# A change to a kernel

A Trainium2 kernel in raw Bass. Each change is traced through the code before it is run; then its result is given, and at the end why.

## The inputs

From the reference program:

~~~python
kernel_name = 'mk_perceiver_d1_seqx_r4_6a655e'
~~~

The reference program's inputs, by name, type and shape:

~~~text
x: float32 [32, 64, 256]
ctx_1024: float32 [32, 1601, 256]
L0_attn_Wr: float32 [256, 256]
L0_attn_Wk: float32 [256, 256]
L0_attn_Wv: float32 [256, 256]
L0_attn_Ww: float32 [256, 256]
L0_attn_Wo: float32 [256, 256]
L0_ffn_gate_w: float32 [8, 256]
L0_ffn_w1: float32 [8, 704, 256]
L0_ffn_w2: float32 [8, 256, 704]
L0_ffn_w3: float32 [8, 704, 256]
L0_ffn_sw1: float32 [704, 256]
L0_ffn_sw2: float32 [256, 704]
L0_ffn_sw3: float32 [704, 256]
~~~

## The kernel

This version passes the check below. Parts that the changes do not touch are left out, as marked.

~~~python
from contextlib import ExitStack
import numpy as np
import concourse.bass as bass
from concourse import mybir
F32 = mybir.dt.float32
F16 = mybir.dt.float16
I32 = mybir.dt.int32
U32 = mybir.dt.uint32
ALU = mybir.AluOpType
ACT = mybir.ActivationFunctionType
AX = mybir.AxisListType
P = 128
B, T, D = 32, 64, 256
N = 1601
KC = D // P
TILES = B * T // P
SEGS = 8
L = -(-N // SEGS)
GB = P // SEGS
GROUPS = B // GB
STEPS = T + SEGS - 1
SLOTS = STEPS + 1
W = L + 1
BIG = 1e30
QC = 2 * L
QUARTERS = SEGS // 2
HC = 2 * QC
UNITS = QUARTERS * TILES
GUNITS = UNITS // GROUPS
GTILES = TILES // GROUPS
LOADS = 2 * TILES
CT = -(-N // P)
CTH = -(-CT // 2)
ROWS_RING = 5
HD = 16
CH = 512
CHUNKS = B * T // CH
CTILES = CH // P
E, HID = 8, 704
HH = HID // 2
HC3 = -(-HH // P)
FULL = HH // P
CB = 4
CODES = -(-STEPS // CB)
MOE_TILES = 2 * TILES + E - 1
EPS_LN = 1e-5
EPS_RMS = float(np.finfo(np.float32).eps)
BELOW = 1.0 - 2.0 ** -24
MID = N + 1
NONE = -16384.0
LW = L + 1
DISTS = 4
HALF_RSQRT_MAGIC = float(0x5F3759DF - 0x00800000)
QB = 32 // SEGS
LEFT = [lane + 1 if lane % SEGS < SEGS - 1 else lane - SEGS + 1 for lane in range(32)]
RIGHT = [lane - 1 if lane % SEGS else lane + SEGS - 1 for lane in range(32)]
FIRST_LANE = [lane // SEGS * SEGS + SEGS - 1 for lane in range(32)]
SPAN = SEGS * L
FAR_ROW = QB * SPAN
LANE_STEP = FAR_ROW - L
FAR_BASE = 31 * LANE_STEP + SPAN
FAR_SIZE = 103 * FAR_ROW
LN_INCS = 2 * CTILES + 1 + 6 + CTILES
STEP_INCS = 2 + 3 * (STEPS - 1)
GATE_OWN = 6 + 2 * CTILES + 1 + 2 + 3
LATENTS_AT = {6: 1, 13: 2, 20: 3}
SHAPED = 13
BACK_INCS = 1 + 3 * STEPS + (STEPS - T)
def bc(ap, n, at):
    ap = ap.unsqueeze(at)
    return ap.to_broadcast([n if k == at else s for k, s in enumerate(ap.shape)])
class Tally:
    def __init__(self):
        self.n = 0
    def __call__(self, by=1):
        self.n += by
        return self.n
def interleave(main, other, each):
    for n, _ in enumerate(main):
        for _ in range(each(n)):
            next(other, None)
    run(other)
def beside(main, other, each):
    for n, _ in enumerate(main):
        for _ in range(each(n)):
            next(other, None)
        yield
    yield from other
def together(*parts):
    parts = list(parts)
    while parts:
        for part in list(parts):
            try:
                next(part)
            except StopIteration:
                parts.remove(part)
        yield
def run(steps):
    for _ in steps:
        pass
def chain(*parts):
    for part in parts:
        yield from part
def unit_rows(u):
    return min(N, (u % QUARTERS + 1) * QC) - u % QUARTERS * QC
def pair_of(pair):
    return 2 * pair, 2 * pair + 1
def ctx_slot(n):
    return n % 4 if n < LOADS // GROUPS else n % 2
def ctx_value(n):
    half = LOADS // GROUPS
    use = n // 4 if n < half else half // 4 + (n - half) // 2
    return 32 * (use + 1)
def code_width(q):
    return min(CB, STEPS - q * CB)
def scan_value(g, step):
    return g * STEP_INCS + 2 + 3 * step
def code_value(g, q, done):
    return 5 * g * CODES + max(5 * q - 1, 0) + done
def codes_end(g, q):
    return 5 * g * CODES + min(5 * q + 9, 5 * CODES)
def dist_slot_value(u):
    return 32 * (u // DISTS + 1)
def rows_value(n):
    return sum(16 if m // 2 % 2 == 0 else 32 for m in range(n % ROWS_RING, n + 1, ROWS_RING))
def behind_second(n):
    if n < 6:
        return 0
    if n < 33:
        return min((n - 6) % 4, 1)
    if n < STEPS:
        return 1
    if n < STEPS + 21:
        return min((n - STEPS) % 3, 1)
    return 1 if n % 4 == 0 else 0
def shared_beside(n):
    return 1 if n % 5 in (1, 3) else 0
def half_chunks(n):
    return range(n % 2 * CTH, min(CT, (n % 2 + 1) * CTH))
def next_half(n):
    return [n + 2] if (n + 2) // (2 * GTILES) == n // (2 * GTILES) else []
def first_halves(pair):
    return [2 * pair, 2 * pair + 1] if pair % GTILES == 0 else []
def rec_order(others):
    yield from others
RUNS = [[("shared", t) for t in range(0, 4)], [("shared", t) for t in range(4, 8)],
        [("shared", t) for t in range(8, 12)], [("routed", t) for t in range(MOE_TILES)], [("shared", t) for t in range(12, 16)]]
FIRST = [sum(len(r) for r in RUNS[:n]) for n in range(len(RUNS))]
UNIT_OF = {unit: FIRST[n] + j for n, r in enumerate(RUNS) for j, unit in enumerate(r)}
def build(nc, x, ctx_nat, ctx_tr, wr_t, wk, wv_t, ww_t, wo_t, gate_t, w1_t, w3_t, w2_t, out):
    stack = ExitStack()
    with stack:
        sem = lambda name: stack.enter_context(nc.semaphore(name))
        psum = [stack.enter_context(nc.psum_tensor(f"bank{i}", [P, 512], F32)) for i in range(8)]
        latents2 = nc.dram_tensor("latents2", (B * T, D), F32).ap()
        kept_terms = nc.dram_tensor("kept_terms", (P, CT * P), F16).ap()
        spaced = nc.dram_tensor("spaced", (GB // QB * FAR_SIZE,), F32).ap()
        sorted_out = nc.dram_tensor("sorted_out", (MOE_TILES * P, D), F32).ap()
        cursor = [nc.sbuf_base + (-nc.sbuf_base) % 32]
        def place(name, free, dt=F32):
            size = int(np.prod(free)) * mybir.dt.size(dt)
            at = cursor[0]
            cursor[0] += size + (-size) % 32
            assert cursor[0] <= nc.sbuf_usable_end, (name, cursor[0], nc.sbuf_usable_end)
            return nc.alloc_sbuf_tensor_at(name, [P] + list(free), dt, offset=at)
        def zone(size):
            at = cursor[0]
            cursor[0] += size + (-size) % 32
            return at
        ident = place("ident", [P])
        ones = place("ones", [P])
        before = place("before", [P])
        blocks = place("blocks", [P])
        row2 = place("row2", [LW], F16)
        lane_i = place("lane_i", [1], I32)
        seg_i = place("seg_i", [1], I32)
# ... lines 177 to 183 left out
        lane_b, pick, own = place("lane_b", [1], I32), place("pick", [SEGS]), place("own", [GB], F16)
# ... lines 185 to 192 left out
        after = cursor[0]
# ... lines 194 to 206 left out
        TABLE = SLOTS * W * 4
        PATH = ROWS_RING * CTH * D * 4 + 3 * CTH * P * 4 + GB * T * 2 + CT * P * 2
        HALF_TILES = 2 * (2 * HH + HC3 * P) * 4
        table_at = [zone(max(TABLE, PATH + HALF_TILES)), zone(TABLE)]
        work_at = cursor[0]
        W_UP, W_DN = 2 * KC * HID * 4, 2 * HC3 * D * 4
        end_at = nc.sbuf_usable_end // 32 * 32
        kept_at = end_at - (W_UP + W_DN + 2 * KC * CH * 4)
        def at(offset):
            cursor[0] = offset
        at(lat_at)
        latT = place("latT", [KC, B * T])
        table, code = [], []
        for g in range(GROUPS):
            at(table_at[g])
            table.append(place(f"table{g}", [SLOTS, W]))
            at(table_at[g])
            code.append(place(f"code{g}", [SLOTS, 2 * W], F16))
        at(table_at[1])
        lat, latn = place("lat", [TILES, D]), [place(f"latn{i}", [CTILES, D]) for i in range(2)]
        more_ctxT = [place(f"ctxT{i}", [2, KC, HC]) for i in (2, 3)]
        assert cursor[0] <= table_at[1] + TABLE
        far = place("far", [SPAN])
        assert cursor[0] <= table_at[1] + TABLE
        at(table_at[1])
        made_terms = place("made_terms", [CT * P], F16)
        made_low, made_high = place("made_low", [CT * P]), place("made_high", [CT * P], F16)
        assert cursor[0] <= table_at[1] + TILES * D * 4
        at(work_at)
        col_min, least = place("col_min", [L]), place("least", [CB, LW])
        passes = [place(f"passes{i}", [CB, LW], F16) for i in range(2)]
        steps = [place(f"steps{i}", [CB, LW], F16) for i in range(2)]
        align_end = work_at + 6 * CB * L * 4 - 2624
        assert cursor[0] <= align_end
        ctxT = [place(f"ctxT{i}", [2, KC, HC]) for i in range(2)] + more_ctxT
        sq = [place(f"sq{i}", [2, KC, QC]) for i in range(2)]
        z = [place(f"z{i}", [QC]) for i in range(2)]
        root = [place(f"root{i}", [QC]) for i in range(2)]
        root2 = [place(f"root2{i}", [QC]) for i in range(2)]
        slope = [place(f"slope{i}", [QC]) for i in range(2)]
        dist = [place(f"dist{i}", [QC]) for i in range(DISTS)]
        at(table_at[0])
        rows_c = [place(f"rows_c{i}", [CTH, D]) for i in range(ROWS_RING)]
        on_path = [place(f"on_path{i}", [CTH, P]) for i in range(3)]
        path_terms, row_terms = place("path_terms", [GB, T], F16), place("row_terms", [CT * P], F16)
        assert cursor[0] <= table_at[0] + PATH
        at(table_at[0] + PATH)
        act_s = [place(f"act_s{i}", [HH]) for i in range(2)]
        hid = [place(f"hid{i}", [HH]) for i in range(2)]
        hidT = [place(f"hidT{i}", [HC3, P]) for i in range(2)]
# ... lines 257 to 297 left out
        built, set_up = sem("built"), sem("set_up")
# ... lines 299 to 302 left out
        cleared, squared, ctx_read, product = sem("cleared"), sem("squared"), sem("ctx_read"), sem("product")
        z_dve, z_act, rooted, refined = sem("z_dve"), sem("z_act"), sem("rooted"), sem("refined")
        slope_dve, slope_act, dist_done = sem("slope_dve"), sem("slope_act"), sem("dist_done")
        dist_out = [sem(f"dist_out{i}") for i in range(DISTS)]
        filled, padded, table_in = sem("filled"), sem("padded"), sem("table_in")
        step_done, coded, barred, back_done, termed, spread = (
            sem(n) for n in ("step_done", "coded", "barred", "back_done", "termed", "spread"))
        numbered, shaped, terms_kept, terms_in = sem("numbered"), sem("shaped"), sem("terms_kept"), sem("terms_in")
# ... lines 311 to 327 left out
        src_crossed, src_turned = sem("src_crossed"), sem("src_turned")
        upped, silued, hid_done, hid_crossed, hidT_act, hidT_dve, downed, y_done = (
            sem(n) for n in ("upped", "silued", "hid_done", "hid_crossed", "hidT_act", "hidT_dve", "downed", "y_done"))
        y_out = [sem(f"y_out{i}") for i in range(2)]
        back_in = [sem(f"back_in{t}") for t in range(TILES)]
        shared_added, result = sem("shared_added"), sem("result")
        BUILT = 18
        SET_UP = 12
        TABLE_IN = 16 * GTILES
        PADDED = 16 * 2 * GB
        x_tiles = x.rearrange("b t d -> (b t) d").rearrange("(n p) d -> p n d", p=P)
        out_tiles = out.rearrange("b t d -> (b t) d").rearrange("(n p) d -> p n d", p=P)
        counts, totals = psum[5][:, 0:TILES * E], psum[5][:, TILES * E:2 * TILES * E]
        places = psum[5][:, 2 * TILES * E:2 * TILES * E + MOE_TILES]
        def path_bank(n, part):
            return psum[2 + n % 2 * 4 + part]
        def shared_x(t, k):
            return h2T[t // CTILES % 2][:, k, t % CTILES * P:(t % CTILES + 1) * P]
        def gpsimd_program(e):
# ... lines 347 to 351 left out
            e.affine_select(out=ident[:, :], in_=ident[:, :], compare_op=ALU.not_equal, fill=1.0, base=0,
                            pattern=[[-1, P]], channel_multiplier=1).then_inc(built, 1)
            e.iota(lane_i[:, :], [[0, 1]], base=0, channel_multiplier=1).then_inc(built, 1)
            iota(row1[:, :], [[1, L]], 1, 0).then_inc(built, 1)
            iota(inject[:, :], [[1, STEPS]], 0, 0).then_inc(built, 1)
            iota(expert_io[:, :], [[1, GB]], 0, 0).then_inc(built, 1)
            e.memset(blocks[:, :], 1.0).then_inc(built, 1)
            e.wait_ge(built, 7)
# ... lines 360 to 367 left out
                            pattern=[[1, P]], channel_multiplier=-1).then_inc(built, 1)
            e.memset(ones[:, :], 1.0).then_inc(built, 1)
            e.memset(tiny[:, :], 1e-30).then_inc(built, 1)
            e.memset(magic[:, :], HALF_RSQRT_MAGIC).then_inc(built, 1)
            for i in range(2):
                e.memset(passes[i][:, :, L:LW], 0.0).then_inc(built, 1)
                e.memset(steps[i][:, :, L:LW], 0.0).then_inc(built, 1)
            def clear_table(g):
                tb = table[g]
                e.memset(tb[:, 0:2, :], BIG).then_inc(cleared, 1)
            e.memset(far[:, :], BIG).then_inc(filled, 1)
            e.memset(dist[QUARTERS - 1][:, N - (QUARTERS - 1) * QC:QC], BIG).then_inc(filled, 1)
            clear_table(0)
            e.wait_ge(bb_done, TILES)
            iota(made_low[:, :], [[2, CT * P]], 2 - MID, 0).then_inc(numbered, 1)
            e.wait_ge(lat_turned, 2 * CHUNKS)
            e.wait_ge(bb_done, TILES)
            e.wait_ge(product, GUNITS)
            e.wait_ge(dist_done, GUNITS)
            e.wait_ge(terms_kept, 16)
            e.wait_ge(padded, PADDED)
            clear_table(1)
            e.wait_ge(gate_own, GATE_OWN * CHUNKS)
# ... lines 391 to 394 left out
            def load_source(k):
                e.indirect_dma_start(
                    out=src[k % 3][:, :], out_offset=None, in_=latents2[:, :],
                    in_offset=bass.IndirectOffsetOnAxis(ap=order[:, k:k + 1], axis=0)).then_inc(src_in[k % 3], 16)
            e.wait_ge(order_known, 3)
            e.wait_ge(latents2_out, 16 * CHUNKS)
# ... lines 401 to 407 left out
            e.wait_ge(downed, 2 * UNIT_OF["routed", MOE_TILES - 1] + 2)
            for t in range(TILES):
                for k in range(2):
                    e.indirect_dma_start(
                        out=back[:, t, k, :], out_offset=None, in_=sorted_out[:, :],
                        in_offset=bass.IndirectOffsetOnAxis(ap=slot_i[:, t, k:k + 1], axis=0)).then_inc(back_in[t], 16)
        def vector_program(e):
            ln_n, gate_n, slot_n = Tally(), Tally(), Tally()
            e.wait_ge(built, BUILT)
            e.tensor_scalar(seg_i[:, :], lane_i[:, :], SEGS - 1, SEGS - 1, ALU.bitwise_and,
                            ALU.bitwise_xor).then_inc(set_up, 1)
            e.wait_ge(set_up, 1)
            e.tensor_copy(seg[:, :], seg_i[:, :]).then_inc(set_up, 1)
            e.wait_ge(set_up, 2)
            e.tensor_scalar(start[:, :], seg[:, :], 0.0, BIG, ALU.is_gt, ALU.mult).then_inc(set_up, 1)
            e.tensor_scalar(shift_rows[:, :], seg[:, :], float(L), -0.5 * MID, ALU.mult, ALU.add).then_inc(set_up, 1)
            e.tensor_scalar(inject[:, :], inject[:, :], seg[:, 0:1], None, ALU.subtract).then_inc(set_up, 1)
            e.tensor_scalar(last[:, :], seg[:, :], float(SEGS - 1), -20000.0, ALU.is_ge, ALU.mult).then_inc(set_up, 1)
            e.wait_ge(set_up, 6)
            e.tensor_scalar(row2[:, 0:L], row1[:, :], shift_rows[:, 0:1], 2.0, ALU.add, ALU.mult).then_inc(set_up, 1)
            e.tensor_scalar(inject[:, :], inject[:, :], float(T), 60000.0 + 2 * N - MID, ALU.is_ge, ALU.mult).then_inc(set_up, 1)
            e.wait_ge(set_up, 8)
            e.tensor_scalar(inject[:, :], inject[:, :], -60000.0, None, ALU.add).then_inc(set_up, 1)
            e.memset(row2[:, L:LW], 0.0).then_inc(set_up, 1)
            for i in range(2):
                e.tensor_scalar(passes[i][:, :, L:LW], passes[i][:, :, L:LW], last[:, 0:1], None, ALU.add).then_inc(set_up, 1)
            e.wait_ge(set_up, SET_UP)
            def layer_norm(n, from_, to):
                for t in range(CTILES):
# ... lines 437 to 468 left out
            def latents(c):
                e.wait_ge(lat_in[c], 16)
                if c >= 2:
                    e.wait_ge(lat_turned, 2 * (c - 1))
                yield from layer_norm(c, lat[:, c * CTILES:(c + 1) * CTILES, :], latn[c % 2])
                yield
            def distance_bias(u):
                pair, i, nq = u // QUARTERS, u % 2, unit_rows(u)
                e.wait_ge(product, u + 1)
                if u >= 2:
                    e.wait_ge(dist_done, u - 1)
                e.tensor_scalar(z[i][:, 0:nq], psum[u % 3][:, 0:nq], bb[:, pair:pair + 1], 0.0, ALU.add,
                                ALU.max).then_inc(z_dve, 1)
            def distance_refine(u):
                i, nq = u % 2, unit_rows(u)
                zi, sl = z[i][:, 0:nq], slope[i][:, 0:nq]
                e.wait_ge(rooted, 2 * (u + 1))
                e.tensor_tensor(zi, zi, root2[i][:, 0:nq], ALU.subtract).then_inc(refined, 1)
                if u < GUNITS:
                    e.tensor_scalar(sl.bitcast(I32), root2[i][:, 0:nq].bitcast(I32), -0.5, HALF_RSQRT_MAGIC, ALU.mult,
                                    ALU.add).then_inc(slope_dve, 1)
                    e.wait_ge(slope_dve, u + 1)
                else:
                    e.wait_ge(slope_act, u + 1 - GUNITS)
                e.wait_ge(refined, 2 * u + 1)
                e.tensor_tensor(zi, zi, sl, ALU.mult).then_inc(refined, 1)
            def distance_add(u):
                i, nq, slot = u % 2, unit_rows(u), u % DISTS
                e.wait_ge(refined, 2 * (u + 1))
                if u >= DISTS:
                    e.wait_ge(dist_out[slot], dist_slot_value(u - DISTS))
                elif slot == QUARTERS - 1:
                    e.wait_ge(filled, 2)
                e.tensor_tensor(dist[slot][:, 0:nq], root[i][:, 0:nq], z[i][:, 0:nq], ALU.add).then_inc(dist_done, 1)
            def distances(g):
                for u in range(g * GUNITS, (g + 1) * GUNITS):
                    if g == 0:
                        distance_bias(u)
                    if u > g * GUNITS:
                        distance_refine(u - 1)
                        distance_add(u - 1)
                    yield
                distance_refine(u)
                distance_add(u)
            def code_least(g, q):
                tb, k0, n = table[g], q * CB, code_width(q)
                e.scalar_tensor_tensor(least[:, 0:n, 0:L], tb[:, k0:k0 + n, 0:L], BELOW, tb[:, k0:k0 + n, 1:W], ALU.mult,
                                       ALU.min).then_inc(coded, 1)
            def code_passes(g, q):
                tb, k0, n, i = table[g], q * CB, code_width(q), q % 2
                e.wait_ge(coded, code_value(g, q, 1))
                e.tensor_tensor(passes[i][:, 0:n, 0:L], least[:, 0:n, 0:L], tb[:, k0 + 1:k0 + n + 1, 0:L],
                                ALU.is_ge).then_inc(coded, 1)
            def code_steps(g, q):
                tb, k0, n, i = table[g], q * CB, code_width(q), q % 2
                e.tensor_tensor(steps[i][:, 0:n, 0:L], least[:, 0:n, 0:L], tb[:, k0:k0 + n, 1:W],
                                ALU.is_lt).then_inc(coded, 1)
            def code_rows(g, q):
                n, i = code_width(q), q % 2
                e.wait_ge(coded, code_value(g, q, 3))
                e.tensor_tensor(steps[i][:, 0:n, :], bc(row2[:, :], n, 1), steps[i][:, 0:n, :],
                                ALU.subtract).then_inc(coded, 1)
            def code_final(g, q):
                k0, n, i = q * CB, code_width(q), q % 2
                e.wait_ge(coded, code_value(g, q, 4))
                e.wait_ge(barred, g * CODES + q + 1)
                e.tensor_tensor(code[g][:, k0:k0 + n, 0:LW], steps[i][:, 0:n, :], passes[i][:, 0:n, :],
                                ALU.add).then_inc(coded, 1)
# ... lines 537 to 550 left out
            def align(g):
                tb = table[g]
                e.wait_ge(table_in, TABLE_IN * (g + 1))
                for step in range(STEPS):
                    prev, cur = tb[:, step, :], tb[:, step + 1, :]
                    if step:
                        e.wait_ge(step_done, scan_value(g, step - 1))
                        e.stream_shuffle(cur[:, 0:1], prev[:, L:W], LEFT).then_inc(step_done, 1)
                    e.tensor_tensor(col_min[:, :], prev[:, 1:W], prev[:, 0:L], ALU.min).then_inc(step_done, 1)
                    code_piece(g, step)
                    first = start[:, 0:1] if step == 0 else cur[:, 0:1]
                    e.wait_ge(step_done, scan_value(g, step) - 1)
                    e.tensor_tensor_scan(cur[:, 1:W], col_min[:, :], cur[:, 1:W], first, ALU.min, ALU.add).then_inc(step_done, 1)
                    yield
                e.wait_ge(step_done, scan_value(g, STEPS - 1))
                for at in range(STEPS % CB, CB):
                    code_piece(g, STEPS // CB * CB + at)
# ... lines 568 to 573 left out
                done(g * BACK_INCS)
                e.memset(th[:, STEPS:SLOTS], float(2 * N - MID)).then_inc(back_done, 1)
                done()
                for step in range(STEPS - 1, -1, -1):
                    old, new = th[:, step + 1:step + 2], th[:, step:step + 1]
                    e.wait_ge(back_done, done.n)
                    e.stream_shuffle(beyond[:, L:LW], old, RIGHT).then_inc(back_done, 1)
                    e.tensor_scalar(beyond[:, 0:L], row2[:, 0:L], old, NONE, ALU.is_gt, ALU.mult).then_inc(back_done, 1)
                    if step == STEPS - 1:
# ... lines 583 to 588 left out
                        e.wait_ge(back_done, done.n)
                        e.tensor_tensor(new, new, inject[:, step:step + 1], ALU.max).then_inc(back_done, 1)
                        done()
                    yield
                assert done.n == BACK_INCS * (g + 1)
                e.wait_ge(back_done, done.n)
                path_features(g)
            def row_features():
                n = Tally()
                e.tensor_scalar(lane_b[:, :], lane_i[:, :], SEGS.bit_length() - 1, QB - 1, ALU.logical_shift_right,
                                ALU.bitwise_xor).then_inc(shaped, 1)
                e.tensor_scalar(pick[:, :], expert_io[:, 0:SEGS], seg[:, 0:1], None, ALU.is_equal).then_inc(shaped, 1)
                e.wait_ge(shaped, n(2))
                yield
                e.tensor_copy(own_b[:, :], lane_b[:, :]).then_inc(shaped, 1)
                e.tensor_tensor(pick_x[:, :], pick[:, 0:1], pick[:, 1:2], ALU.add).then_inc(shaped, 1)
                e.scalar_tensor_tensor(pick_k[:, :], pick[:, 2:3], 64.0, pick[:, 3:4], ALU.mult, ALU.add).then_inc(shaped, 1)
                e.scalar_tensor_tensor(pick_c[:, :], pick[:, 4:5], -64.0, pick[:, 5:6], ALU.mult, ALU.subtract).then_inc(shaped, 1)
                e.wait_ge(shaped, n(4))
                e.tensor_scalar(own[:, :], expert_io[:, :], own_b[:, 0:1], None, ALU.is_equal).then_inc(shaped, 1)
                n()
                yield
                e.wait_ge(numbered, 1)
                e.tensor_scalar(made_terms[:, :], made_low[:, :], pick_x[:, 0:1], pick_k[:, 0:1], ALU.mult,
                                ALU.add).then_inc(shaped, 1)
                yield
                e.tensor_tensor(made_low[:, :], made_low[:, :], made_low[:, :], ALU.mult).then_inc(shaped, 1)
                e.wait_ge(shaped, n(2))
                yield
                e.tensor_scalar(made_high[:, :], made_low[:, :], 1.0 / 64, None, ALU.mult).then_inc(shaped, 1)
                e.wait_ge(shaped, n())
                yield
                e.scalar_tensor_tensor(made_low[:, :], made_high[:, :], -64.0, made_low[:, :], ALU.mult,
                                       ALU.add).then_inc(shaped, 1)
                yield
                e.scalar_tensor_tensor(made_terms[:, :], made_high[:, :], pick[:, 4:5], made_terms[:, :], ALU.mult,
                                       ALU.add).then_inc(shaped, 1)
                e.wait_ge(shaped, n(2))
                yield
                e.scalar_tensor_tensor(made_terms[:, :], made_low[:, :], pick[:, 5:6], made_terms[:, :], ALU.mult,
                                       ALU.add).then_inc(shaped, 1)
                assert n() == SHAPED
                yield
            def path_features(g):
                n = Tally()
                n(9 * g)
                lim, lohi, low, sums = (beyond[:, 0:T + 1], beyond[:, T + 1:2 * T + 1], beyond[:, 2 * T + 1:3 * T + 1],
                                        passed[:, 0:T])
                e.stream_shuffle(lim, threshold[g][:, 0:T + 1], FIRST_LANE).then_inc(termed, 1)
                e.wait_ge(termed, n())
                e.tensor_scalar(lim, lim, float(-MID), None, ALU.max).then_inc(termed, 1)
                e.wait_ge(termed, n())
                e.tensor_tensor(lohi, beyond[:, 0:T], beyond[:, 1:T + 1], ALU.mult).then_inc(termed, 1)
                e.tensor_scalar(sums, beyond[:, 0:T], pick[:, 0:1], pick_c[:, 0:1], ALU.mult, ALU.add).then_inc(termed, 1)
                e.wait_ge(termed, n(2))
                e.tensor_scalar(high[:, :], lohi, 1.0 / 64, None, ALU.mult).then_inc(termed, 1)
                e.scalar_tensor_tensor(sums, beyond[:, 1:T + 1], pick[:, 1:2], sums, ALU.mult, ALU.add).then_inc(termed, 1)
                e.wait_ge(termed, n(2))
                e.scalar_tensor_tensor(low, high[:, :], -64.0, lohi, ALU.mult, ALU.add).then_inc(termed, 1)
                e.scalar_tensor_tensor(sums, high[:, :], pick[:, 2:3], sums, ALU.mult, ALU.subtract).then_inc(termed, 1)
                e.wait_ge(termed, n(2))
                e.scalar_tensor_tensor(feature[:, :], low, pick[:, 3:4], sums, ALU.mult, ALU.add).then_inc(termed, 1)
                e.wait_ge(termed, n())
                if g:
                    e.wait_ge(weighed, 2 * GTILES * g)
                e.tensor_tensor(path_terms[:, :, :], bc(feature[:, :], GB, 1), bc(own[:, :], T, 2), ALU.mult).then_inc(spread, 1)
            def add_rows(pairs):
                for pair in pairs:
                    for _ in range(4):
                        yield
                    e.wait_ge(rows_read, 2 * (pair + 1))
                    if pair == 0:
                        e.wait_ge(x_in, 16)
                    e.tensor_tensor(xr[:, pair, :], xr[:, pair, :], psum[pair % 2][:, 0:D], ALU.add).then_inc(added, 1)
                    yield
            def recurrence(c):
# ... lines 665 to 669 left out
                else:
                    e.wait_ge(product, UNITS)
                    e.wait_ge(dist_done, UNITS)
                yield from layer_norm(CHUNKS + 2 * c, xr[:, t0:t0 + CTILES, :], hn)
                yield
# ... lines 675 to 749 left out
            def gate_hidden(h):
                i = h % 2
                e.wait_ge(upped, 2 * h + 2)
                e.wait_ge(silued, h + 1)
                if h >= 2:
                    e.wait_ge(hid_crossed, h - 1)
                e.tensor_tensor(hid[i][:, :], psum[2 * i + 1][:, 0:HH], act_s[i][:, :], ALU.mult).then_inc(hid_done, 1)
            def turn_hidden(h):
                i, r = h % 2, HH - FULL * P
                e.wait_ge(hidT_act, h + 1)
                if h >= 2:
                    e.wait_ge(downed, h - 1)
                e.tensor_copy(hidT[i][0:r, FULL, :], psum[6][0:r, FULL * P:(FULL + 1) * P]).then_inc(hidT_dve, 1)
            def take_output(kind, t):
                n = UNIT_OF[kind, t]
                e.wait_ge(downed, 2 * n + 2)
                if kind == "shared":
                    e.tensor_tensor(xr[:, t, :], xr[:, t, :], psum[7][:, 0:D], ALU.add).then_inc(y_done, 1)
                else:
                    if t == 0:
                        e.wait_ge(placed, 2 * CHUNKS)
                    if t >= 2:
                        e.wait_ge(y_out[t % 2], 16 * (t // 2))
                    e.tensor_copy(y_sb[t % 2][:, :], psum[7][:, 0:D]).then_inc(y_done, 1)
# ... lines 774 to 786 left out
            def first_hidden(units):
                if units[0] == ("shared", 0):
                    e.wait_ge(rows_read, 2 * 8)
# ... lines 790 to 851 left out
            def slots():
# ... lines 853 to 868 left out
                e.wait_ge(slots_own, slot_n())
                e.tensor_single_scalar(tiles_i[:, :], tiles_i[:, :], 7, ALU.logical_shift_right).then_inc(slots_own, 1)
                e.wait_ge(slots_own, slot_n())
                e.tensor_copy(tiles_f[:, :], tiles_i[:, :]).then_inc(slots_own, 1)
# ... lines 873 to 898 left out
                e.tensor_single_scalar(tile_of_i[:, :, :], slot_i[:, :, :].bitcast(I32), 7,
                                       ALU.logical_shift_right).then_inc(slots_own, 1)
                e.tensor_single_scalar(place_of_i[:, :, :], slot_i[:, :, :].bitcast(I32), P - 1,
                                       ALU.bitwise_and).then_inc(slots_own, 1)
                e.wait_ge(slots_own, slot_n(2))
                e.tensor_copy(tile_of[:, :, :], tile_of_i[:, :, :]).then_inc(slots_own, 1)
# ... lines 905 to 947 left out
        def scalar_program(e):
# ... lines 949 to 965 left out
            def squares(u):
                n, q = divmod(u, 2)
                nq, i = unit_rows(u), u % 2
                e.wait_ge(ctx_in[ctx_slot(n)], ctx_value(n))
                if u >= 2:
                    e.wait_ge(product, u - 1)
                e.activation(sq[i][:, :, :, 0:nq], ctxT[ctx_slot(n)][:, :, :, q * QC:q * QC + nq],
                             ACT.Square).then_inc(squared, 1)
            def distance_roots(u):
# ... lines 975 to 978 left out
                else:
                    e.wait_ge(product, u + 1)
                    e.wait_ge(dist_done, u - 1)
                    e.activation(zi, psum[u % 3][:, 0:nq], ACT.Relu, bias=bb[:, pair:pair + 1]).then_inc(z_act, 1)
                    e.wait_ge(z_act, u - GUNITS + 1)
# ... lines 984 to 990 left out
            def distances(g):
                squares(g * GUNITS)
                for u in range(g * GUNITS, (g + 1) * GUNITS):
                    if u + 1 < (g + 1) * GUNITS:
                        squares(u + 1)
                    distance_roots(u)
                    yield
            def code_bar(g, q):
                n, i = code_width(q), q % 2
                e.wait_ge(coded, code_value(g, q, 2))
                e.activation(passes[i][:, 0:n, 0:L], passes[i][:, 0:n, 0:L], ACT.Copy, scale=NONE).then_inc(barred, 1)
            def align(g):
                for step in range(STEPS):
                    if step % CB == 2 and step > CB:
                        code_bar(g, step // CB - 1)
                    yield
                code_bar(g, CODES - 1)
                for step in range(STEPS):
                    yield
            def path_mask(n):
                m, left = on_path[n % 3], (len(half_chunks(n)) - 4) * P
                e.wait_ge(weighed, n + 1)
                if n >= 3:
                    e.wait_ge(rows_read, n - 2)
                e.activation(m[:, 0:4, :], path_bank(n, 0)[:, :].rearrange("p (c t) -> p c t", t=P), ACT.Relu).then_inc(folded, 1)
                e.activation(m[:, 4:4 + left // P, :], path_bank(n, 1)[:, 0:left].rearrange("p (c t) -> p c t", t=P),
                             ACT.Relu).then_inc(folded, 1)
                e.wait_ge(folded, 2 * n + 2)
                e.activation(m[:, 0:4 + left // P, :], m[:, 0:4 + left // P, :], ACT.Relu, bias=ones[:, 0:1],
                             scale=-1.0).then_inc(masked, 1)
            def add_rows(pairs):
                for pair in pairs:
                    for n in first_halves(pair):
                        path_mask(n)
                    yield
                    for half in range(2):
                        for n in next_half(2 * pair + half):
                            path_mask(n)
                        yield
                    yield
                    yield
            def key_weights():
                for k in range(KC):
                    e.wait_ge(ks_found, k + 1)
                    e.activation(w_ks[:, k, :], psum[4 + k][:, 0:D], ACT.Copy).then_inc(ks_done, 1)
            def norm_root(n):
                for _ in range(2):
                    yield
                e.wait_ge(ln, LN_INCS * n + 2 * CTILES + 1)
                e.activation(ln_a[:, :], ln_b[:, :], ACT.Sqrt).then_inc(ln_root, 1)
                for _ in range(4):
                    yield
# ... lines 1043 to 1084 left out
            def turn_source(t):
                e.wait_ge(src_crossed, t + 1)
                if t >= 2:
                    e.wait_ge(upped, 4 * UNIT_OF["routed", t - 2] + 4)
                e.activation(srcT[t % 2][:, :, :], psum[5][:, 0:D].rearrange("p (k n) -> p k n", k=KC),
                             ACT.Copy).then_inc(src_turned, 1)
            def silu_hidden(h):
                i = h % 2
                e.wait_ge(upped, 2 * h + 1)
                if h >= 2:
                    e.wait_ge(hid_done, h - 1)
                e.activation(act_s[i][:, :], psum[2 * i][:, 0:HH], ACT.Silu).then_inc(silued, 1)
            def turn_hidden(h):
                i = h % 2
                e.wait_ge(hid_crossed, h + 1)
                if h >= 2:
                    e.wait_ge(downed, h - 1)
                e.activation(hidT[i][:, 0:FULL, :], psum[6][:, 0:FULL * P].rearrange("p (c n) -> p c n", c=FULL),
                             ACT.Copy).then_inc(hidT_act, 1)
# ... lines 1104 to 1130 left out
                def gate(oc):
                    n = n0 + oc
                    e.wait_ge(projected, 4 * n + 1)
                    e.wait_ge(mixed, n)
                    e.activation(gate_r[:, :], psum[4][:, :], ACT.Sigmoid).then_inc(gated, 1)
                def rest(oc):
                    n = n0 + oc
                    e.wait_ge(projected, 4 * n + 2)
                    e.wait_ge(scanned, n)
                    e.activation(decay[:, :], psum[5][:, :], ACT.Sigmoid).then_inc(decayed, 1)
                    e.wait_ge(projected, 4 * n + 3)
                    e.activation(val[:, oc, :], psum[6][:, :], ACT.Copy).then_inc(valued, 1)
                def square(oc):
                    e.wait_ge(mixed, n0 + oc + 1)
                    e.activation(mix2[:, oc, :], mix[:, oc, :], ACT.Square).then_inc(mixed2, 1)
# ... lines 1146 to 1184 left out
        def tensor_program(e):
            def latents(c):
                e.wait_ge(ln, LN_INCS * (c + 1))
                for h in range(2):
                    if c:
                        e.wait_ge(lat_turned, 2 * c + h - 1)
                    for k in range(KC):
                        for j in range(2):
                            last = e.transpose(psum[6 + h][:, (2 * k + j) * P:(2 * k + j + 1) * P],
                                               latn[c % 2][:, 2 * h + j, k * P:(k + 1) * P], ident[:, :])
                    last.then_inc(lat_crossed, 1)
# ... lines 1196 to 1215 left out
            def path_weigh(n):
                pair = n // 2
                e.wait_ge(spread, pair // GTILES + 1)
                if n == 0:
                    e.wait_ge(terms_in, 16)
# ... lines 1221 to 1259 left out
            def key_weights():
                e.wait_ge(rec_in, 16 * 6)
                for k in range(KC):
                    for oc in range(KC):
                        last = e.matmul(psum[4 + k][:, oc * P:(oc + 1) * P], w_k[:, oc, k * P:(k + 1) * P], blocks[:, :],
                                        start=True, stop=True)
                    last.then_inc(ks_found, 1)
            def project(w, oc, bank):
                for k in range(KC):
                    last = e.matmul(psum[bank][:, :], w[:, k, oc * P:(oc + 1) * P], hT[:, k, :], start=(k == 0),
                                    stop=(k == KC - 1))
                last.then_inc(projected, 1)
# ... lines 1272 to 1349 left out
            def prepare(t):
                e.wait_ge(src_in[t % 3], 16 * (t // 3 + 1))
                if t:
                    e.wait_ge(src_turned, t)
                else:
                    e.wait_ge(order_known, 3)
                for k in range(KC):
                    last = e.transpose(psum[5][:, k * P:(k + 1) * P], src[t % 3][:, k * P:(k + 1) * P], ident[:, :])
                last.then_inc(src_crossed, 1)
                return e.value_load(tile_expert[0:1, t:t + 1], min_val=0, max_val=E - 1)
            def up(h, kind, t, half, ex):
                i = h % 2
                if kind == "shared":
                    e.wait_ge(h2_turned, 2 * (t // CTILES) + 2)
                    if h == 0:
                        e.wait_ge(shared_in, 16 * 6)
                        e.wait_ge(added, 8)
                        e.wait_ge(folded, 4 * GTILES)
                elif half == 0:
                    e.wait_ge(src_turned, t + 1)
# ... lines 1370 to 1387 left out
            def turn(h):
                i = h % 2
                e.wait_ge(hid_done, h + 1)
                if h:
                    e.wait_ge(hidT_act, h)
                    e.wait_ge(hidT_dve, h)
                for c in range(HC3):
                    r = min(P, HH - c * P)
                    last = e.transpose(psum[6][0:r, c * P:(c + 1) * P], hid[i][:, c * P:c * P + r], ident[:, :])
                last.then_inc(hid_crossed, 1)
# ... lines 1398 to 1445 left out
            def last_recurrence():
                c, t0, n0 = CHUNKS - 1, TILES - CTILES, KC * (CHUNKS - 1)
                first = [2 * UNIT_OF["shared", t] for t in range(8, 12)]
                def rise(unit):
                    for half in range(2):
                        up(first[unit] + half, "shared", 8 + unit, half, None)
                def cross(unit):
                    for half in range(2):
                        turn(first[unit] + half)
                def fall(unit):
                    for half in range(2):
                        down(first[unit] + half, "shared", 8 + unit, half, None)
# ... lines 1458 to 1470 left out
                for oc in range(KC):
# ... lines 1472 to 1481 left out
                    else:
                        e.wait_ge(hidT_act, first[0] + 2)
                        e.wait_ge(hidT_dve, first[0] + 2)
                    project(w_v, oc, 6)
                    e.wait_ge(kv_done, n) if oc else e.wait_ge(y_done, 8)
                    project(w_ks, oc, 7)
                e.wait_ge(gated, n0 + KC)
# ... lines 1489 to 1553 left out
        def sync_program(e):
            def load_ctxT(n):
                i, pair, half = ctx_slot(n), n // 2, n % 2
                c0, c1 = half * HC, min(N, (half + 1) * HC)
                for b in range(2):
                    e.dma_start(ctxT[i][:, b, :, 0:c1 - c0],
                                ctx_tr[pair_of(pair)[b]].rearrange("(k p) i -> p k i", p=P)[:, :, c0:c1]).then_inc(ctx_in[i], 16)
            def following(n):
                later = [m for m in range(n + 1, LOADS) if ctx_slot(m) == ctx_slot(n)]
                return later[:1]
# ... lines 1564 to 1577 left out
            def load_up(tile_, n, signal):
                for m, source in enumerate((w1_t, w3_t)):
                    e.dma_start(tile_[:, m, :, :], source[n].rearrange("(k p) n -> p k n", p=P)).then_inc(signal, 16)
            def load_dn(tile_, n, signal):
                for half in range(2):
                    r0 = half * HH
                    e.dma_start(tile_[:, half * HC3:half * HC3 + FULL, :],
                                w2_t[n, r0:r0 + FULL * P, :].rearrange("(k p) n -> p k n", p=P)).then_inc(signal, 16)
                    e.dma_start(tile_[0:HH - FULL * P, half * HC3 + FULL, :],
                                w2_t[n, r0 + FULL * P:r0 + HH, :]).then_inc(signal, 16)
            def store_latents2(c):
                t0 = c * CTILES
                e.wait_ge(ln, LN_INCS * (CHUNKS + 2 * c + 2))
                e.dma_start(latents2.rearrange("(n p) d -> p n d", p=P)[:, t0:t0 + CTILES, :],
                            hn[:, :, :]).then_inc(latents2_out, 16)
            def in_quadrant(b):
                return b % GB // QB * FAR_SIZE + FAR_BASE + b % QB * (SPAN - SEGS * FAR_ROW)
            def pad_distance(b):
                for row in (1 - SEGS, T):
                    e.dma_start(bass.AP(spaced.tensor, in_quadrant(b) + row * FAR_ROW, [[FAR_ROW, SEGS - 1], [1, SPAN]]),
                                far[0:SEGS - 1, :]).then_inc(padded, 16)
            def store_distance(u):
                pair, q = divmod(u, QUARTERS)
                i = u % DISTS
                e.wait_ge(dist_done, u + 1)
                if u == GUNITS:
                    e.wait_ge(table_in, TABLE_IN)
                for b in range(2):
                    e.dma_start(bass.AP(spaced.tensor, in_quadrant(pair_of(pair)[b]) + q * QC, [[FAR_ROW, T], [1, QC]]),
                                dist[i][b * T:(b + 1) * T, :]).then_inc(dist_out[i], 16)
            def load_table(pair):
                g, first = pair // GTILES, 2 * pair % GB
                lane = 32 - SEGS * (first % QB + 2)
                part = first // QB * 32 + lane
                e.wait_ge(padded, PADDED)
                e.wait_ge(cleared, g + 1)
                for i in range(DISTS):
                    e.wait_ge(dist_out[i], dist_slot_value(QUARTERS * pair + i))
                e.dma_start(table[g][part:part + 2 * SEGS, 1:1 + STEPS, 1:1 + L],
                            bass.AP(spaced.tensor, first // QB * FAR_SIZE + SPAN + lane * LANE_STEP,
                                    [[LANE_STEP, 2 * SEGS], [FAR_ROW, STEPS], [1, L]])).then_inc(table_in, 16)
            for c in range(CHUNKS):
                e.dma_start(lat[:, c * CTILES:(c + 1) * CTILES, :],
                            x_tiles[:, c * CTILES:(c + 1) * CTILES, :]).then_inc(lat_in[c], 16)
            for n in range(4):
                load_ctxT(n)
            e.wait_ge(filled, 1)
            for b in range(GB):
                pad_distance(b)
            for u in range(UNITS):
                if u % 2:
                    for m in following(u // 2):
                        e.wait_ge(ctx_read, u + 1)
                        e.wait_ge(squared, u + 1)
                        load_ctxT(m)
                if u % GUNITS:
                    store_distance(u - 1)
                    if u % QUARTERS == 1 and u % GUNITS > QUARTERS:
# ... lines 1636 to 1639 left out
                if u == GUNITS - 1:
                    e.wait_ge(shaped, SHAPED)
                    e.dma_start(kept_terms[:, :], made_terms[:, :]).then_inc(terms_kept, 16)
            e.wait_ge(product, UNITS)
# ... lines 1644 to 1647 left out
            for n in range(ROWS_RING):
                load_rows(n)
            e.wait_ge(dist_done, UNITS)
            for i in range(DISTS):
                e.wait_ge(dist_out[i], dist_slot_value(UNITS - DISTS + i))
            for tile_, source in ((w_k, wk), (w_r, wr_t), (w_v, wv_t), (w_w, ww_t), (w_o, wo_t), (w_g, gate_t)):
                e.dma_start(tile_[:, :, :], source.rearrange("(k p) n -> p k n", p=P)).then_inc(rec_in, 16)
            def add_rows(pairs):
                for pair in pairs:
                    yield
                    for half in range(2):
                        for b in range(2):
                            load_rows(4 * pair + 2 * half + b + ROWS_RING)
                        yield
                    yield
                    yield
            def recurrence(c):
                for _ in range(6 + 2 + 3 * KC + 2 + 6):
                    yield
                store_latents2(c)
                yield
# ... lines 1669 to 1699 left out
def kernel(x, ctx_1024, L0_attn_Wr, L0_attn_Wk, L0_attn_Wv, L0_attn_Ww, L0_attn_Wo, L0_ffn_gate_w,
# ... lines 1701 to 1711 left out
    aps = [nc.dram_tensor(n, a.shape, mybir.dt.from_np(a.dtype), kind="ExternalInput").ap() for n, a in arrays.items()]
    result = nc.dram_tensor("out_dram", (B, T, D), F32, kind="ExternalOutput").ap()
# ... lines 1714 to 1716 left out
~~~

## The check

Each version is built for the chip and then run in the instruction-level simulator with its race detector on. The run must end, and the outputs must be finite and agree with the reference within bounds. A version can fail by a data race, a semaphore race, a deadlock, NaN or inf, wrong values, a read of memory that it has not written, or a refusal by the build. The simulator fills memory that was never written with NaN and refuses most reads of bytes that still belong to an earlier tile.

## Change 1, to the kernel above

~~~diff
--- before.py
+++ after.py
@@ -51,15 +51,11 @@
 LW = L + 1
 DISTS = 4
 HALF_RSQRT_MAGIC = float(0x5F3759DF - 0x00800000)
-QB = 32 // SEGS
-LEFT = [lane + 1 if lane % SEGS < SEGS - 1 else lane - SEGS + 1 for lane in range(32)]
-RIGHT = [lane - 1 if lane % SEGS else lane + SEGS - 1 for lane in range(32)]
-FIRST_LANE = [lane // SEGS * SEGS + SEGS - 1 for lane in range(32)]
-SPAN = SEGS * L
-FAR_ROW = QB * SPAN
-LANE_STEP = FAR_ROW - L
-FAR_BASE = 31 * LANE_STEP + SPAN
-FAR_SIZE = 103 * FAR_ROW
+LEFT = [lane - 1 if lane % SEGS else lane + SEGS - 1 for lane in range(32)]
+RIGHT = [lane + 1 if lane % SEGS < SEGS - 1 else lane - SEGS + 1 for lane in range(32)]
+FIRST_LANE = [lane // SEGS * SEGS for lane in range(32)]
+LANE = STEPS * W
+PAD = (SEGS - 1) * W
 LN_INCS = 2 * CTILES + 1 + 6 + CTILES
 STEP_INCS = 2 + 3 * (STEPS - 1)
 GATE_OWN = 6 + 2 * CTILES + 1 + 2 + 3
@@ -154,7 +150,7 @@
         psum = [stack.enter_context(nc.psum_tensor(f"bank{i}", [P, 512], F32)) for i in range(8)]
         latents2 = nc.dram_tensor("latents2", (B * T, D), F32).ap()
         kept_terms = nc.dram_tensor("kept_terms", (P, CT * P), F16).ap()
-        spaced = nc.dram_tensor("spaced", (GB // QB * FAR_SIZE,), F32).ap()
+        spaced = nc.dram_tensor("spaced", (P, LANE), F32).ap()
         sorted_out = nc.dram_tensor("sorted_out", (MOE_TILES * P, D), F32).ap()
         cursor = [nc.sbuf_base + (-nc.sbuf_base) % 32]
         def place(name, free, dt=F32):
@@ -226,7 +222,7 @@
         lat, latn = place("lat", [TILES, D]), [place(f"latn{i}", [CTILES, D]) for i in range(2)]
         more_ctxT = [place(f"ctxT{i}", [2, KC, HC]) for i in (2, 3)]
         assert cursor[0] <= table_at[1] + TABLE
-        far = place("far", [SPAN])
+        far = place("far", [PAD])
         assert cursor[0] <= table_at[1] + TABLE
         at(table_at[1])
         made_terms = place("made_terms", [CT * P], F16)
@@ -334,7 +330,7 @@
         BUILT = 18
         SET_UP = 12
         TABLE_IN = 16 * GTILES
-        PADDED = 16 * 2 * GB
+        PADDED = 16 * 2
         x_tiles = x.rearrange("b t d -> (b t) d").rearrange("(n p) d -> p n d", p=P)
         out_tiles = out.rearrange("b t d -> (b t) d").rearrange("(n p) d -> p n d", p=P)
         counts, totals = psum[5][:, 0:TILES * E], psum[5][:, TILES * E:2 * TILES * E]
@@ -374,7 +370,7 @@
                 e.memset(steps[i][:, :, L:LW], 0.0).then_inc(built, 1)
             def clear_table(g):
                 tb = table[g]
-                e.memset(tb[:, 0:2, :], BIG).then_inc(cleared, 1)
+                e.memset(tb[:, 0:1, :], BIG).then_inc(cleared, 1)
             e.memset(far[:, :], BIG).then_inc(filled, 1)
             e.memset(dist[QUARTERS - 1][:, N - (QUARTERS - 1) * QC:QC], BIG).then_inc(filled, 1)
             clear_table(0)
@@ -414,8 +410,7 @@
         def vector_program(e):
             ln_n, gate_n, slot_n = Tally(), Tally(), Tally()
             e.wait_ge(built, BUILT)
-            e.tensor_scalar(seg_i[:, :], lane_i[:, :], SEGS - 1, SEGS - 1, ALU.bitwise_and,
-                            ALU.bitwise_xor).then_inc(set_up, 1)
+            e.tensor_single_scalar(seg_i[:, :], lane_i[:, :], SEGS - 1, ALU.bitwise_and).then_inc(set_up, 1)
             e.wait_ge(set_up, 1)
             e.tensor_copy(seg[:, :], seg_i[:, :]).then_inc(set_up, 1)
             e.wait_ge(set_up, 2)
@@ -595,8 +590,8 @@
                 path_features(g)
             def row_features():
                 n = Tally()
-                e.tensor_scalar(lane_b[:, :], lane_i[:, :], SEGS.bit_length() - 1, QB - 1, ALU.logical_shift_right,
-                                ALU.bitwise_xor).then_inc(shaped, 1)
+                e.tensor_single_scalar(lane_b[:, :], lane_i[:, :], SEGS.bit_length() - 1,
+                                       ALU.logical_shift_right).then_inc(shaped, 1)
                 e.tensor_scalar(pick[:, :], expert_io[:, 0:SEGS], seg[:, 0:1], None, ALU.is_equal).then_inc(shaped, 1)
                 e.wait_ge(shaped, n(2))
                 yield
@@ -1590,40 +1585,33 @@
                 e.wait_ge(ln, LN_INCS * (CHUNKS + 2 * c + 2))
                 e.dma_start(latents2.rearrange("(n p) d -> p n d", p=P)[:, t0:t0 + CTILES, :],
                             hn[:, :, :]).then_inc(latents2_out, 16)
-            def in_quadrant(b):
-                return b % GB // QB * FAR_SIZE + FAR_BASE + b % QB * (SPAN - SEGS * FAR_ROW)
-            def pad_distance(b):
-                for row in (1 - SEGS, T):
-                    e.dma_start(bass.AP(spaced.tensor, in_quadrant(b) + row * FAR_ROW, [[FAR_ROW, SEGS - 1], [1, SPAN]]),
-                                far[0:SEGS - 1, :]).then_inc(padded, 16)
             def store_distance(u):
                 pair, q = divmod(u, QUARTERS)
                 i = u % DISTS
                 e.wait_ge(dist_done, u + 1)
+                if u == 0:
+                    e.wait_ge(padded, PADDED)
                 if u == GUNITS:
                     e.wait_ge(table_in, TABLE_IN)
                 for b in range(2):
-                    e.dma_start(bass.AP(spaced.tensor, in_quadrant(pair_of(pair)[b]) + q * QC, [[FAR_ROW, T], [1, QC]]),
-                                dist[i][b * T:(b + 1) * T, :]).then_inc(dist_out[i], 16)
+                    at_lane = pair_of(pair)[b] % GB * SEGS * LANE + 2 * q * (LANE + W) + 1
+                    e.dma_start(bass.AP(spaced.tensor, at_lane, [[W, T], [LANE + W, 2], [1, L]]),
+                                dist[i][b * T:(b + 1) * T, :].rearrange("p (s c) -> p s c", s=2)).then_inc(dist_out[i], 16)
             def load_table(pair):
-                g, first = pair // GTILES, 2 * pair % GB
-                lane = 32 - SEGS * (first % QB + 2)
-                part = first // QB * 32 + lane
-                e.wait_ge(padded, PADDED)
+                g, part = pair // GTILES, 2 * pair % GB * SEGS
                 e.wait_ge(cleared, g + 1)
                 for i in range(DISTS):
                     e.wait_ge(dist_out[i], dist_slot_value(QUARTERS * pair + i))
-                e.dma_start(table[g][part:part + 2 * SEGS, 1:1 + STEPS, 1:1 + L],
-                            bass.AP(spaced.tensor, first // QB * FAR_SIZE + SPAN + lane * LANE_STEP,
-                                    [[LANE_STEP, 2 * SEGS], [FAR_ROW, STEPS], [1, L]])).then_inc(table_in, 16)
+                e.dma_start(table[g][part:part + 2 * SEGS, 1:SLOTS, :].rearrange("p r c -> p (r c)"),
+                            spaced[part:part + 2 * SEGS, :]).then_inc(table_in, 16)
             for c in range(CHUNKS):
                 e.dma_start(lat[:, c * CTILES:(c + 1) * CTILES, :],
                             x_tiles[:, c * CTILES:(c + 1) * CTILES, :]).then_inc(lat_in[c], 16)
             for n in range(4):
                 load_ctxT(n)
             e.wait_ge(filled, 1)
-            for b in range(GB):
-                pad_distance(b)
+            e.dma_start(spaced[:, 0:PAD], far[:, :]).then_inc(padded, 16)
+            e.dma_start(spaced[:, T * W:LANE], far[:, :]).then_inc(padded, 16)
             for u in range(UNITS):
                 if u % 2:
                     for m in following(u // 2):
~~~

### Trace

1. Hunks in order.
 - Constants: `LEFT`, `RIGHT` and `FIRST_LANE` are mirrored. `QB`, `SPAN`, `FAR_ROW`, `LANE_STEP`, `FAR_BASE` and `FAR_SIZE` go. `LANE = STEPS * W` and `PAD = (SEGS - 1) * W` come.
 - `spaced` becomes a DRAM tensor (P, LANE).
 - `far` becomes [PAD].
 - `PADDED` becomes 32.
 - `clear_table` writes row 0 only.
 - `seg_i` is lane & 7.
 - `lane_b` is lane >> 3.
 - `store_distance` has new addresses and a wait on `padded` at u == 0. `load_table` copies whole rows 1..71 and no longer waits on `padded`. Sixteen batches of pad DMAs become two DMAs.

2. Numbers. L = 201, W = 202, STEPS = 71, SLOTS = 72, QC = 402, GB = 16, GUNITS = 32, LANE = 14342 and PAD = 1414. `far` shrinks from 1608 to 1414 floats, so both asserts after it get slacker. The tensors placed after `at(table_at[1])` do not move.

3. Is the lane mirror complete? Seven of every eight lanes take the left neighbour: segment s now sits on lane 8b+s, and `LEFT` gives lane-1, which is segment s-1. Segment 0 takes lane+7, which is segment 7; before, lane 7 (segment 0) took lane 0 (segment 7). `RIGHT` gives s+1, with 7 wrapping to 0. `FIRST_LANE` gives the lane of segment 0. All stay inside 32 lanes. `start`, `last`, `shift_rows`, `inject` and `pick` derive from `seg`, so they follow the mirror. `lane_b` at lane 8b+s is b, which `own` compares with `expert_io`. `made_terms` and `path_terms` use the same lanes, so their terms still meet. path_weigh is partly left out; its printed part names no lane order.

4. Semaphore counts of the two replaced vector ops. `seg_i` still gives one `set_up`, so the waits 1, 2, 6, 8, 12 hold. `lane_b` still gives one `shaped`, so the assertion with `SHAPED` = 13 stays true. Both are int32 bitwise ops with an immediate; the Trainium skill on raw-bit mode gives AND and logical shifts as exact on the 32-bit lane. Legal and exact.

5. Store address. Element (t, j, c) of quarter q, batch b goes to b*8*LANE + 2q*(LANE+W) + 1 + t*W + j*(LANE+W) + c. With s = 2q+j that is lane 8b+s, row t+s, column 1+c.
 - First: b=0, q=0, t=0 gives lane 0 row 0 column 1.
 - Middle: q=1, j=1, t=30 gives lane 3 row 33.
 - Last: b=15, q=3, j=1, t=63, c=200 gives 1721040+87264+1+12726+14544+200 = 1835775, and the tensor holds 1835776 elements. In bounds.

 The SBUF side, 402 columns viewed as (2, 201) on 64 partitions, has shape [64, 2, 201], equal to the DRAM pattern. Partitions come from dim 0 alone. Does it name an element twice? Rows are 202 apart with runs of 201, and the two segments lie in different lanes, so no.

6. Do the old and new skews agree? The old address for lane 31-s was `FAR_BASE` minus s*(FAR_ROW-L), so step r read time r-s at column offset s*L. The new row t+s holds time t. Same value at the same step. The last seven columns of quarter 3 (395..401) still hold BIG from the `dist[QUARTERS - 1]` memset, and `distance_add` writes only 0:nq.

7. Pads. The DMA to `spaced[:, 0:PAD]` covers rows 0..6, and `spaced[:, T * W:LANE]` starts at 12928 and spans 1414 elements, rows 64..70. Segment s needs pad at rows 0..s-1 and s+64..70; both are inside. The rest of the pads, column 0 apart, is overwritten by data, a new write after write. Could a pad land after data? Each pad adds 16, only those two add to it, and the sync queue stops at `e.wait_ge(padded, PADDED)` in `store_distance(0)`, called at u=1, before any store is issued. All later stores and loads follow on that queue. That orders them, on completed writes rather than on issue order.

8. `far` is read by these DMAs after `e.wait_ge(filled, 1)`, the first memset. All 128 partitions are filled. `clear_table(1)` waits `padded` >= 32 before table 1 reuses the zone. The reduced total of 32 matches two DMAs, so no hang.

9. Load. `part` = (2*pair % 16)*8: pair 0 gives 0..15, pair 3 gives 48..63, pair 7 gives 112..127, pair 8 gives 0 in group 1. Both sides are [16, 14342]; rows 1..71 are adjacent in the tile, so the merge is a plain view of 57368 bytes per partition. The four waits are `dist_out[i]` >= 32*(pair+1), which both batch halves of each quarter raise. Group 1 overwriting the same DRAM is gated at u == 32 by `table_in` >= 128. The pads from group 0 survive since the data region is the same. The caller at lines 1636 to 1639 is left out, unchanged.

10. Row 1 column 0 was set by the memset of rows 0:2. Is it still BIG? The load brings `spaced` row 0 column 0, which is a pad element, and no store touches column 0. Step 1 reads `prev[:, 0:L]` of row 1 and sees BIG. Row 0 comes from the memset. Memset and load no longer touch the same bytes, and the load still waits `cleared` >= g+1, which stands for the freed zone.

11. Column 0 of rows 7..63 in `spaced`: who writes it? Neither pad nor store does. The load copies it, so if the DRAM starts as NaN, NaN lands in table rows 8..64, column 0. Does an engine read it? At step k >= 1 the `stream_shuffle(cur[:, 0:1], prev[:, L:W], LEFT)` writes row k+1 column 0, for rows 2..71, before the scan uses it as `first`; the wait `scan_value(g, step) - 1` covers the shuffle. The scan itself takes `cur[:, 1:W]`, and `col_min` reads `prev`, already finished. `code_least` and `code_passes` read rows that the pieces follow; code_piece is left out, but its order against the steps is not altered. So no computation consumes the gap. What remains is whether a DMA that merely moves unwritten DRAM is refused; the Trainium skill does not say.

12. Is the shuffle's write ordered after the DMA's new write of column 0? `align` begins with `e.wait_ge(table_in, TABLE_IN * (g + 1))`, 128 or 256, on the same vector queue, the full count of all eight loads of the group. Ordered.

13. Weighing. Mapping, bounds, counts and ordering close by the printed lines. The riskiest new access is the whole-row load that carries unwritten column 0 of rows 7..63; the shuffle into `cur[:, 0:1]` overwrites each such cell before any arithmetic. If the simulator objects to the copy itself, a never-written read would be the first failure. The forecast is a pass, with that copy as the main doubt.

Verdict before the run: it passes the check (chance of passing: 62 in 100).

### Result

The version produced NaN or inf.

~~~text
NonfiniteError: spaced has 912 nan elements, 0.3974341096081439%
~~~

## Trying a fix

Step 11 found this. Each `load_table` copies 16 lanes, and 57 unwritten column-0 cells in each make 912, of 16 * 14342 = 229472 elements, the message's 0.3974 percent. The pad DMAs must write those cells before any load; filling all rows keeps the whole-row load.

~~~diff
--- before.py
+++ after.py
@@ -331,5 +331,5 @@
         SET_UP = 12
         TABLE_IN = 16 * GTILES
-        PADDED = 16 * 2
+        PADDED = 16 * -(-LANE // PAD)
         x_tiles = x.rearrange("b t d -> (b t) d").rearrange("(n p) d -> p n d", p=P)
         out_tiles = out.rearrange("b t d -> (b t) d").rearrange("(n p) d -> p n d", p=P)
@@ -1611,6 +1611,7 @@
                 load_ctxT(n)
             e.wait_ge(filled, 1)
-            e.dma_start(spaced[:, 0:PAD], far[:, :]).then_inc(padded, 16)
-            e.dma_start(spaced[:, T * W:LANE], far[:, :]).then_inc(padded, 16)
+            for p0 in range(0, LANE, PAD):
+                p1 = min(LANE, p0 + PAD)
+                e.dma_start(spaced[:, p0:p1], far[:, 0:p1 - p0]).then_inc(padded, 16)
             for u in range(UNITS):
                 if u % 2:
~~~

Ten DMAs of 1414 elements and one of 202 cover all 14342 elements of each lane without overlap, so column 0 is BIG everywhere. Eleven increments of 16 give 176, which `PADDED` now computes; `store_distance(0)` and the wait before `clear_table(1)` use it. The stores overwrite more pad cells, but only after that full count. `far` and the space totals stay. The main doubt is a fault in the new lane order that the NaN refusal hid, perhaps in left-out lines. Chance of passing: 86 in 100.

The patched version passed the check.

The run confirms that the load finds no NaN once the eleven DMAs have written each lane whole; the patched version was not run on a chip. It removes the read of unwritten memory and so quiets the check; as far as the printed lines show, it alters no result. "The pad DMAs must write those cells" is too strong: a load in runs of L, as before the change, would leave column 0 out, with `clear_table` again covering row 1. Given up are the change's two pad DMAs: eleven now write the data cells first too, before the first store.

## Why change 1 failed

The rule is the check's own: memory that was never written is filled with NaN, and a NaN in the source of a DMA is enough to fail, with no arithmetic on it. The kernel before the change kept to it by loading `1:1 + L` in runs of L, so table column 0 was never moved.

The unwritten cells are placeholders, so likely only the checker objects. On a chip (not run) they would hold arbitrary bytes, replaced before use as far as the printed `align` shows; `code_piece` is left out.

The trace in hindsight. Step 11 found the exact cells, "Column 0 of rows 7..63 in `spaced`", and then asked only whether an engine computes on them. It left open whether a copy of unwritten bytes is refused. The check's own text answers that: unwritten memory is NaN, and NaN and a read of memory that the version has not written are both failures. The source `spaced[part:part + 2 * SEGS, :]` takes all 71 rows of a lane, while the `[1, L]` runs at `+ 1` skip one element per row, so the first load was bound to fail.

Step 13 repeated the error: it ranked the copy as a doubt when it was certain on every schedule, and expected a never-written read where the reported class is NaN. The overwrite by the shuffle in steps 11 and 12 holds. It shows, as far as the printed lines go, that the results are unharmed, not that the check accepts the load. Step 2 has a harmless slip: only one assert after `far` gets slacker, since the next one follows a fresh `at(table_at[1])`. The addresses and waits of steps 5, 7 and 9 hold too, and the patched version keeps the store and the load as they were.

To carry over. When strided DMA loads of a DRAM scratch tensor become whole-row loads, list every element of each row and who writes it first. In this simulator a copied NaN fails the check even where later code overwrites it.
